# Gated cross-attention, top-4 mixture-of-experts feed-forward and a ternary-weight MLP

A Trainium2 kernel in raw Bass, and a series of changes to it. Each change is traced through the code, then its result is given.

Each engine runs its own instruction stream, and named semaphores are the only order between streams. For eight batches and sixteen heads the tensor engine issues `score_rows` one batch ahead for the row maxima, then `score_cols` for the scores that the scalar engine exponentiates, then `values`; the vector engine takes maxima, normalises and adds residuals. Queries and keys are split into three bf16 parts by the scalar, vector and Pool engines, and the sync engine writes them to DRAM and reads them back stacked. PSUM banks 6 and 7 are shared by transposes, projections and splits: each `take` names the count that ends its own use of a bank, and the next `take` of that bank waits for that count. The expert loop and the ternary MLP follow the attention passes.

## The inputs

The reference program's inputs, by name, type and shape:

~~~text
x: float32 [8, 112, 256]
ctx_2048: float32 [8, 375, 512]
mask_BxS2_if0: int32 [8, 375]
g_xattn: float32 [2]
g_ffn: float32 [2]
L0_xattn_w_qkv: float32 [768, 256]
L0_xattn_w_proj: float32 [256, 256]
L0_xattn_b_proj: float32 [256]
L0_ffn_gate_w: float32 [16, 256]
L0_ffn_ws_in: float32 [256, 256]
L0_ffn_vs_in: float32 [256, 256]
L0_ffn_ws_out: float32 [256, 256]
L0_ffn_e_win: float32 [16, 256, 128]
L0_ffn_e_vin: float32 [16, 256, 128]
L0_ffn_e_wout: float32 [16, 128, 256]
L1_xattn_W_in: float32 [256, 256]
L1_xattn_b_in: float32 [256]
L1_xattn_g_res: float32 [256]
L1_xattn_g_init: float32 [512]
L1_ffn_W1: float32 [1024, 256]
L1_ffn_b1: float32 [1024]
L1_ffn_W2: float32 [256, 1024]
L1_ffn_b2: float32 [256]
~~~

## The kernel

This version passes the check below. Parts that the changes do not touch are left out, as marked.

~~~python
import math
import struct
from contextlib import ExitStack
import concourse.bass as bass
import concourse.mybir as mybir
F32 = mybir.dt.float32
BF16 = mybir.dt.bfloat16
I32 = mybir.dt.int32
ALU = mybir.AluOpType
ACT = mybir.ActivationFunctionType
AX = mybir.AxisListType
B, T, D = 8, 112, 256
S, DC = 375, 512
NH, DH = 16, 16
KEYS = S + T
CH, NCH = 125, 3
KPAD = CH * (NCH + 1)
HALF, HT = 2, 4
W = HT * T
NE, TOPK, HID = 16, 4, 128
NU = NE + 2
H4 = 4 * D
RB = 6 * DH
Q_PART = (0, 0, 0, 1, 1, 2)
K_PART = (0, 1, 2, 0, 1, 0)
LN_EPS = 1e-5
LOGP = -0.001
DT = -math.log(-math.expm1(LOGP))
BCOEF = math.exp(LOGP)
SCORE_ROWS = (0, 1, 4)
NCOMP = 4
EARLY = 7
QB, Q_EPS = 127.0, 1e-5
ONE_PAIR = struct.unpack("f", struct.pack("I", 0x3F803F80))[0]
MAGIC = 1.5 * 2.0 ** 23
def flamingo(nc, x, ctx_in, patch_lens, g_xattn, g_ffn, w_qkv, w_proj, b_proj, gate_w, ws_in, vs_in,
             ws_out, e_win, e_vin, e_wout, w_in, b_in, g_res, g_init, w1, b1, w2, b2, out):
    kscr = nc.dram_tensor("k_parts", (3, D, B, KEYS), BF16, kind="Internal").ap()
    qscr = nc.dram_tensor("q_parts", (3, D, B * T), BF16, kind="Internal").ap()
    cscr = nc.dram_tensor("combine_rows", (NE, B * T), F32, kind="Internal").ap()
    with ExitStack() as stack:
        def sb(name, shape, dt=F32):
            return stack.enter_context(nc.sbuf_tensor(name, shape, dt))
        def sem(name):
            return stack.enter_context(nc.semaphore(name))
        PS = stack.enter_context(nc.psum_tensor("banks", [128, 8, 512], F32))
        def bank(i):
            return PS[:, i, :]
# ... lines 49 to 109 left out
        def cut(region, at, n):
            return region[:, at:at + n]
# ... lines 112 to 144 left out
        in_mrow, cscr_out, y_out = sem("in_mrow"), sem("cscr_out"), sem("y_out")
        names = ("const ones_pad tanh_g gbp_s gb_s wt_pe wt_act wt_dve ln_stats ln_rs ln_x xnt_pe xnt_act xnt_dve "
                 "qk_pe sp_hi sp_r1 sp_mid sp_lo ct_pe v_pad v_pe v_own sq_act rs_pool u_dve xb_pool "
                 "a_pe max_dve mt_pe m_hi m_lo b_pe exp_act av_pe o_act nt_pe as_dve at_pe att_act pj_pe x1_dve "
                 "hin_pe vin_pe silu_act t_dve h_dve out_pe x2_dve gt_pe th_act cmb_dve cT_pe cT_act "
                 "abs_act ws_pe ws_dve tq_dve w1t_pe w12_act w12_dve m_dve cs_pe eq_dve cnt_pe keep_pool dd_dve e_act wdep_dve "
# ... lines 151 to 153 left out
        SPLITS = ([("qk", i) for i in range(4)] + [("ctx", 0), ("ctx", 1), ("ctx", 2)]
                  + [("qk", 4 + i) for i in range(4)] + [("ctx", c) for c in range(3, B)])
        SP_AT = {k: n for n, k in enumerate(SPLITS)}
        WRITES = [2 if kind == "ctx" else 1 if i % 4 < 2 else 3 for kind, i in SPLITS]
        def parts_written(n):
            return parts_out[n % NCOMP], 16 * sum(WRITES[k] for k in range(n % NCOMP, n + 1, NCOMP))
# ... lines 160 to 164 left out
        def l_slot(e, stage):
            at = {"xh": 0, "win": 1, "xq": 2, "w1": 3, "gelu": 4, "hq": 5, "w2": 6, "pre": -1}[stage]
            t, r = divmod(e - 2 - at, 3)
            return t if r == 0 and 0 <= t < HT else None
        def qk_bank(i):
            return (4, 5, 0, 2)[i] if i < 4 else 6 + i % 2
        block = stack.enter_context(nc.Block())
        @block.sync
        def _(sp):
# ... lines 174 to 179 left out
            def load_ctx(c):
                if c >= 3:
                    sp.wait_ge(s["ct_pe"], c - 2)
                    sp.wait_ge(s["v_pad"], c - 2)
                    sp.wait_ge(s["u_dve"], c - 2)
                sp.dma_start(ctxs[0:CH, c % 3, :, :],
                             ctx_in[c].rearrange("(k p) d -> p k d", p=CH)).then_inc(in_ctx[c % 3], 16)
            def write_parts(n):
                kind, i = SPLITS[n]
                sp.wait_ge(s["sp_lo"], n + 1)
                sem_, _ = parts_written(n)
                parts = comp[n % NCOMP]
                if kind == "ctx":
                    for g_ in range(2):
                        sp.dma_start(kscr[:, g_ * 128:(g_ + 1) * 128, i, 0:S].rearrange("a r t -> r a t"),
                                     parts[:, :, g_ * S:(g_ + 1) * S]).then_inc(sem_, 16)
                    return
                h, m = divmod(i, 4)
                src = parts[:, :, 0:W]
                if m < 2:
                    sp.dma_start(qscr[:, m * 128:(m + 1) * 128, h * W:(h + 1) * W].rearrange("a r t -> r a t"), src)\
                        .then_inc(sem_, 16)
                else:
                    for a_ in range(3):
                        sp.dma_start(kscr[a_, (m - 2) * 128:(m - 1) * 128, h * HT:(h + 1) * HT, S:KEYS],
                                     parts[:, a_, 0:W].rearrange("p (b t) -> p b t", b=HT)).then_inc(sem_, 16)
            def read_k(c):
                for n in [SP_AT[("ctx", c)]] + [SP_AT[("qk", 4 * (c // HT) + i)] for i in (2, 3)]:
                    sp.wait_ge(*parts_written(n))
                if c >= 3:
                    sp.wait_ge(s["exp_act"], NH * (c - 2))
                for j, part in enumerate(K_PART):
                    sp.dma_start(kst[j * DH:(j + 1) * DH, c % 3, :, 0:KEYS],
                                 kscr[part, :, c, :].rearrange("(h r) t -> r h t", r=DH)).then_inc(in_kst[c % 3], 16)
            def read_q(h):
                for i in (0, 1):
                    sp.wait_ge(*parts_written(SP_AT[("qk", 4 * h + i)]))
                for j, part in enumerate(Q_PART):
                    sp.dma_start(qst[j * DH:(j + 1) * DH, :, h * W:(h + 1) * W],
                                 qscr[part, :, h * W:(h + 1) * W].rearrange("(h r) t -> r h t", r=DH))\
                        .then_inc(in_qst[h], 16)
            def write_max(b):
                sp.wait_ge(s["m_lo"], b + 1)
                for j in range(2):
                    sp.dma_start(qst[RB + j:RB + j + 1, :, b * T:(b + 1) * T],
                                 mrow[0:NH, b % 2, j, :]).then_inc(in_mrow, 16)
            load_ctx(0)
            load_ctx(1)
            load_x(1)
            load_ctx(2)
            write_parts(0)
            write_parts(1)
            read_q(0)
            write_parts(2)
            write_parts(3)
            write_parts(4)
            read_k(0)
            write_parts(5)
            write_parts(6)
            read_k(1)
            write_max(0)
            read_k(2)
            load_ctx(3)
            for b in range(B):
                if b == 0:
                    write_parts(7)
                    write_parts(8)
                if b + 1 < B:
                    write_max(b + 1)
                if b == 1:
                    read_q(1)
                if b == 0:
                    write_parts(9)
                    write_parts(10)
                if b + 3 < B:
                    write_parts(SP_AT[("ctx", b + 3)])
                if b + 4 < B:
                    load_ctx(b + 4)
                if b + 3 < B:
                    read_k(b + 3)
            def load_ring(i):
                e = i % NU
                r = ring[:, i % 4, :]
                if i >= 4:
                    sp.wait_ge(s["out_pe"], i - 3)
                else:
                    sp.wait_ge(s["wt_act"], 4)
                    sp.wait_ge(s["wt_dve"], 3)
                if e < 2:
                    cols = slice(e * HID, (e + 1) * HID)
                    wi, vi, wo = ws_in[:, cols], vs_in[:, cols], ws_out[e * HID:(e + 1) * HID, :]
                else:
                    wi, vi, wo = e_win[e - 2], e_vin[e - 2], e_wout[e - 2]
                for k, w_ in ((0, wi), (1, vi)):
                    sp.dma_start(r[:, k * 2 * HID:(k + 1) * 2 * HID].rearrange("p (k h) -> p k h", k=2),
                                 w_.rearrange("(k p) h -> p k h", p=128)).then_inc(in_ring[i % 4], 16)
                sp.dma_start(r[:, 4 * HID:6 * HID], wo).then_inc(in_ring[i % 4], 16)
            for i in range(4):
                load_ring(i)
            sp.wait_ge(s["exp_act"], NH * B)
            for h in range(HALF):
                sp.wait_ge(s["cT_act"], h + 1)
                sp.dma_start(cscr[:, h * W:(h + 1) * W], cTs[:, :]).then_inc(cscr_out, 16)
                sp.wait_ge(cscr_out, 16 * (h + 1))
                for e in range(NU):
                    i = h * NU + e
                    if e >= 2:
                        j = h * NE + e - 2
                        if j >= 4:
                            sp.wait_ge(s["h_dve"], j - 3)
                        sp.dma_start(cb[j % 4], cscr[e - 2:e - 1, h * W:(h + 1) * W].broadcast_to([128, W]))\
                            .then_inc(in_cb[j % 4], 16)
                    if i >= 4 - 2 and i + 2 < HALF * NU and i + 2 >= 4:
                        load_ring(i + 2)
                    if i == 1:
                        sp.dma_start(w1s.rearrange("p (i c) -> p i c", i=8),
# ... lines 296 to 303 left out
        def _(pool):
# ... lines 305 to 328 left out
            def ln_rs(k):
                pool.wait_ge(s["ln_stats"], k + 1)
                r = rs[0:T, k % 2]
                link(g.tensor_scalar(r[:, 0, :], mv[0:T, k % 2, :, 1], 1.0, LN_EPS, ALU.mult, ALU.add))
                g.tensor_tensor(r[:, 1, :], r[:, 0, :], mhalf[0:T, :], ALU.pow).then_inc(s["ln_rs"], 1)
            def split(n):
                width = 2 * S if SPLITS[n][0] == "ctx" else W
                pool.wait_ge(s["sp_r1"], n + 1)
                c_ = comp[n % NCOMP]
                if n < EARLY:
                    pool.wait_ge(s["sp_mid"], n + 1)
                else:
                    link(g.tensor_scalar(c_[:, 1, 0:width], r1[:, n % 2, 0:width], 1.0, 0.0, ALU.mult, ALU.add))
                g.tensor_tensor(c_[:, 2, 0:width], r1[:, n % 2, 0:width], c_[:, 1, 0:width],
# ... lines 343 to 379 left out
            for b in range(B):
# ... lines 381 to 383 left out
                if b == 1:
                    pool.wait_ge(s["gbp_s"], 1)
                    pool.wait_ge(s["ln_x"], B)
                    for t in range(B):
                        last = g.tensor_tensor(xs[0:T, t, :], xs[0:T, t, :], gbp[0:T, :], ALU.add)
# ... lines 389 to 432 left out
        def _(act):
# ... lines 434 to 452 left out
            def w_out(half_):
                act.wait_ge(s["wt_pe"], 2 * half_ + 1)
                a.activation(wT[:, 0, 512 * half_:512 * half_ + 512], bank(half_), ACT.Copy).then_inc(s["wt_act"], 1)
            def xnt(k):
                h = k % 2
                act.wait_ge(s["xnt_pe"], 2 * k + 1)
                a.activation(xnT[:, 0, h * W:(h + 1) * W], bank(6)[:, 0:W], ACT.Copy).then_inc(s["xnt_act"], 1)
            def split_hi(n):
                kind, i = SPLITS[n]
                if n >= NCOMP:
                    act.wait_ge(*parts_written(n - NCOMP))
                if kind == "ctx":
                    act.wait_ge(s["ct_pe"], i + 1)
                    a.activation(comp[n % NCOMP][:, 0, :].rearrange("p (g t) -> p g t", g=2), PS[:, 6:8, 0:S],
                                 ACT.Copy).then_inc(s["sp_hi"], 1)
                else:
                    act.wait_ge(s["qk_pe"], i + 1)
                    a.activation(comp[n % NCOMP][:, 0, 0:W], bank(qk_bank(i))[:, 0:W], ACT.Copy,
                                 scale=DH ** -0.5 if i % 4 < 2 else 1.0).then_inc(s["sp_hi"], 1)
            def split_mid(n):
                width = 2 * S if SPLITS[n][0] == "ctx" else W
                act.wait_ge(s["sp_r1"], n + 1)
                a.activation(comp[n % NCOMP][:, 1, 0:width], r1[:, n % 2, 0:width], ACT.Copy).then_inc(s["sp_mid"], 1)
            def v_own(c):
                act.wait_ge(s["v_pe"], c + 1)
                if c >= 2:
                    act.wait_ge(s["av_pe"], NH * (c - 1))
                a.activation(vst[0:T, c % 2, NCH, :, 0:DH], bank(7)[0:T, 0:D].rearrange("p (h d) -> p h d", d=DH),
                             ACT.Copy).then_inc(s["v_own"], 1)
            def square(c):
                act.wait_ge(in_ctx[c % 3], 16 * (c // 3 + 1))
                if c >= 1:
                    act.wait_ge(s["sq_act"], c)
                a.activation(sqj[0:T, :], ctxs[0:T, c % 3, 0, :], ACT.Square,
                             accum_out=ssq[0:T, c:c + 1]).then_inc(s["sq_act"], 1)
# ... lines 488 to 502 left out
            def gate_tanh(h):
                act.wait_ge(s["gt_pe"], h + 1)
                if h:
                    act.wait_ge(s["cmb_dve"], h)
                a.activation(gth[0:T, :, :].rearrange("p t e -> p (t e)"), bank(6)[0:T, 0:HT * NE], ACT.Tanh,
                             scale=0.5).then_inc(s["th_act"], 1)
            def rows_out(h):
                act.wait_ge(s["cT_pe"], h + 1)
                if h:
                    act.wait_ge(cscr_out, 16 * h)
                a.activation(cTs[:, :], bank(7)[0:NE, 0:W], ACT.Copy).then_inc(s["cT_act"], 1)
            w_out(0)
            xnt(0)
            w_out(1)
            load_small()
            for n in range(5):
                split_hi(n)
                if n >= 1:
                    split_mid(n - 1)
            split_mid(4)
            v_own(0)
            square(0)
            for c in (1, 2):
                split_hi(4 + c)
                square(c)
                split_mid(4 + c)
            act.wait_ge(in_small, 16 * 8)
            a.activation(tg[:, :], gates[:, :], ACT.Tanh).then_inc(s["tanh_g"], 1)
            act.wait_ge(s["wt_pe"], 5)
            for k in range(2):
                a.mul(winT[:, k, :], bank(6)[:, k * D:(k + 1) * D], gres[:, k:k + 1]).then_inc(s["wt_act"], 1)
            m_hi(0)
            for b in range(B):
                for h in range(NH):
                    if h == 1 and b >= 1:
                        o_out(b - 1)
                    n = NH * b + h
                    act.wait_ge(s["b_pe"], n + 1)
                    if n >= 4:
                        act.wait_ge(s["av_pe"], n - 3)
                    a.activation(ex[0:CH, n % 4, :], bank(2 + n % 2)[0:CH, 0:W], ACT.Exp).then_inc(s["exp_act"], 1)
                    if h == 4 and b == 0:
                        xnt(1)
                    if h == (6 if b else 5) and b + 1 < B:
                        v_own(b + 1)
                    if h in (7, 11) and b == 0:
                        for n in ((7, 8) if h == 7 else (9, 10)):
                            split_hi(n)
                    if h == 8 and b >= 1:
                        att_out(b - 1)
                    if h == 11 and b + 1 < B:
                        m_hi(b + 1)
                    if h == 13 and b + 3 < B:
                        square(b + 3)
                    if h == 0 and 1 <= b <= B - 3:
                        split_hi(SP_AT[("ctx", b + 2)])
                    if h == 3 and b == 6:
                        xnt(2)
                    if h == 14 and b == 6:
                        gate_tanh(0)
                    if h == 14 and b == 7:
                        rows_out(0)
            o_out(B - 1)
            att_out(B - 1)
            def ternary_out(k):
                act.wait_ge(s["w1t_pe"], 2 * k + 1)
                src = bank(6).bitcast(BF16)
                if k == 0:
                    a.activation(w1T[:, 0, :], src, ACT.Copy).then_inc(s["w12_act"], 1)
                else:
                    a.activation(w2T[:, :, 0:128], src.rearrange("p (k c) -> p k c", k=8), ACT.Copy)\
                        .then_inc(s["w12_act"], 1)
            def xht_out(t):
                act.wait_ge(s["xht_pe"], t + 1)
                a.activation(xhT[t % HT], bank(l_bank("xh", t))[:, 0:2 * T], ACT.Copy).then_inc(s["xht_act"], 1)
            def xqt_out(t):
                act.wait_ge(s["xqt_pe"], t + 1)
                a.activation(xqT[t % HT], bank(l_bank("xq", t)).bitcast(BF16)[:, 0:2 * T], ACT.Copy)\
                    .then_inc(s["xqt_act"], 1)
            def gelu(t):
                act.wait_ge(s["h1_dve"], t + 1)
                a.activation(h1[t % HT][0:T, :], h1[t % HT][0:T, :], ACT.Gelu).then_inc(s["gelu_act"], 1)
            def scale_up(t):
                act.wait_ge(s["s2_dve"], t + 1)
                a.activation(h1[t % HT][0:T, :], h1[t % HT][0:T, :], ACT.Identity, bias=magic[0:T, :],
                             scale=lc[0:T, t % HT, 14:15]).then_inc(s["hr_act"], 1)
            def hqt_out(t):
                act.wait_ge(s["hqt_pe"], t + 1)
                a.activation(hqT[t % HT], bank(l_bank("hq", t)).bitcast(BF16)[:, 0:8 * T], ACT.Copy)\
                    .then_inc(s["hqt_act"], 1)
            for h in range(HALF):
                for e in range(NU):
                    i = h * NU + e
                    act.wait_ge(s["hin_pe"], i + 1)
# ... lines 597 to 599 left out
                    if h == 0:
                        if e == 2:
                            xnt(3)
                        if e == 5:
                            gate_tanh(1)
# ... lines 605 to 613 left out
                        if e == 16:
                            act.wait_ge(s["dd_dve"], 1)
                            a.activation(bm[0:T, :], keep[0:T, :], ACT.Exp, scale=-DT).then_inc(s["e_act"], 1)
                    else:
                        for stage, step in (("xh", xht_out), ("gelu", gelu), ("hq", scale_up), ("xq", xqt_out),
                                            ("hq", hqt_out)):
# ... lines 620 to 627 left out
        def _(pe):
            mm, tr = nc.tensor.matmul, nc.tensor.transpose
            pe.wait_ge(s["const"], 1)
            def w_t(half_):
# ... lines 632 to 634 left out
                for k in range(2):
                    for i in range(4):
                        blk = 4 * half_ + i
                        src = (wq_st[:, blk * D + k * 128:blk * D + (k + 1) * 128] if blk < 6 else
                               ring[:, 2, (blk - 6) * D + k * 128:(blk - 6) * D + (k + 1) * 128])
                        last = tr(bank(2 * k + half_)[:, 128 * i:128 * (i + 1)], src, ident[:, :])
# ... lines 641 to 660 left out
            def ln_t(k):
                h = k % 2
                pe.wait_ge(s["ln_x"], HT * (k + 1))
                take(6, s["xnt_act"], k + 1)
                take(7, s["xnt_dve"], k + 1)
                for c in range(2):
                    for t in range(HT):
                        last = tr(bank(6 + c)[:, t * T:(t + 1) * T], xn[0:T, t, c * 128:(c + 1) * 128],
                                  ident[0:T, 0:T])
                    last.then_inc(s["xnt_pe"], 1)
# ... lines 671 to 673 left out
            def qk(i):
                h, m = divmod(i, 4)
                xnt_ready(h)
                if h == 0:
                    pe.wait_ge(s["wt_act"], 1)
                    pe.wait_ge(s["wt_dve"], 1)
                else:
                    take(qk_bank(i), s["sp_r1"], SP_AT[("qk", i)] + 1)
                for c in range(2):
# ... lines 683 to 696 left out
            def own_v(c):
                take(7, s["v_own"], c + 1)
                for k in range(2):
                    last = mm(bank(7)[0:T, 0:D], xnT[:, k, c * T:(c + 1) * T], wT[:, k, 2 * D:3 * D],
                              start=k == 0, stop=k == 1)
                last.then_inc(s["v_pe"], 1)
# ... lines 703 to 711 left out
            def max_t(b):
                take(7, s["m_lo"], b + 1)
                pe.wait_ge(s["max_dve"], NH * (b + 1))
                tr(bank(7)[0:NH, 0:T], nm[0:T, b % 2, :], ident[0:T, 0:T]).then_inc(s["mt_pe"], 1)
# ... lines 716 to 727 left out
            def values(b, h):
# ... lines 729 to 736 left out
                for c in range(NCH + 1):
                    rows = CH if c < NCH else T
                    last = mm(bank(5)[32 * j:32 * j + 32, i * T:(i + 1) * T], vst[0:rows, b % 2, c, h, :],
                              ex[0:rows, n % 4, c * T:(c + 1) * T], start=c == 0, stop=c == NCH)
                last.then_inc(s["av_pe"], 1)
            def norm_t(b):
                pe.wait_ge(s["o_act"], b + 1)
                take(6, s["as_dve"], b + 1)
                for i in range(4):
                    last = tr(bank(6)[0:T, 128 * i:128 * (i + 1)], osb[:, i * T:(i + 1) * T], ident[:, :])
                last.then_inc(s["nt_pe"], 1)
# ... lines 748 to 753 left out
            def project(b):
                take(6, s["x1_dve"], b + 1)
                for k in range(2):
                    last = mm(bank(6)[0:T, 0:D], attT[:, k * T:(k + 1) * T], wT[:, k, 3 * D:4 * D],
                              start=k == 0, stop=k == 1)
                last.then_inc(s["pj_pe"], 1)
            def gate_logits(h):
                take(6, s["th_act"], h + 1)
                pe.wait_ge(s["wt_dve"], 3)
                xnt_ready(2 + h)
                for t in range(HT):
                    for k in range(2):
                        at = h * W + t * T
                        last = mm(bank(6)[0:T, t * NE:(t + 1) * NE], xnT[:, k, at:at + T], gateT[:, k, :],
                                  start=k == 0, stop=k == 1)
                last.then_inc(s["gt_pe"], 1)
            def combine_t(h):
                take(7, s["cT_act"], h + 1)
                pe.wait_ge(s["cmb_dve"], h + 1)
                for t in range(HT):
                    last = tr(bank(7)[0:NE, t * T:(t + 1) * T], gsg[0:T, t, :], ident[0:T, 0:T])
                last.then_inc(s["cT_pe"], 1)
            w_t(0)
            ln_t(0)
            w_t(1)
            for i in range(4):
                qk(i)
            ctx_t(0)
            pe.wait_ge(s["wt_act"], 2)
            pe.wait_ge(s["wt_dve"], 2)
            own_v(0)
            ctx_t(1)
            ctx_t(2)
            w_in_t()
            pe.wait_ge(s["sp_r1"], 4)
            for h in range(NH):
                score_rows(0, h)
            max_t(0)
            for b in range(B):
                for h in range(NH):
                    if b + 1 < B:
                        for j in range(min(5 * h // 3, NH), min(5 * (h + 1) // 3, NH)):
                            score_rows(b + 1, j)
                    score_cols(b, h)
                    if h >= 2:
                        values(b, h - 2)
                    if h == 2 and b == 0:
                        ln_t(1)
                    if h == 4 and b >= 1:
                        norm_t(b - 1)
                    if h == (5 if b else 3) and b + 1 < B:
                        own_v(b + 1)
                    if h in (5, 10) and b == 0:
                        for i in ((4, 5) if h == 5 else (6, 7)):
                            qk(i)
                    if h == 7 and b >= 1:
                        att_t(b - 1)
                    if h == 10 and b >= 1:
                        project(b - 1)
                    if h == 11 and b + 1 < B:
                        max_t(b + 1)
                    if h == 2 and b == 6:
                        ln_t(2)
                    if h == 13 and b == 6:
                        gate_logits(0)
                    if h == 13 and b == 7:
                        combine_t(0)
                if b + 3 < B:
                    ctx_t(b + 3)
                values(b, NH - 2)
                values(b, NH - 1)
            norm_t(B - 1)
            att_t(B - 1)
            project(B - 1)
            def up(i):
                h = i // NU
                r = ring[:, i % 4, :]
                xnt_ready(2 + h)
                pe.wait_ge(in_ring[i % 4], 48 * (i // 4 + 1))
                if i >= 2:
                    pe.wait_ge(s["t_dve"], i - 1)
                for v, name in ((0, "hin_pe"), (1, "vin_pe")):
                    for k in range(2):
                        last = mm(bank(2 * (i % 2) + v)[:, 0:W], r[:, (2 * v + k) * HID:(2 * v + k + 1) * HID],
                                  xnT[:, k, h * W:(h + 1) * W], start=k == 0, stop=k == 1)
                    last.then_inc(s[name], 1)
            def down(i):
                h, e = divmod(i, NU)
                if e == 0:
                    if h:
                        pe.wait_ge(s["x2_dve"], HT * h)
                if e < 2:
                    pe.wait_ge(s["t_dve"], i + 1)
                else:
                    pe.wait_ge(s["h_dve"], h * NE + e - 1)
                for t in range(HT):
                    last = mm(bank(4 + t // 2)[0:T, (t % 2) * D:(t % 2 + 1) * D], h_sb[i % 2][:, t * T:(t + 1) * T],
                              ring[:, i % 4, 4 * HID:6 * HID], start=e == 0 and t % 2 == 0, stop=e == NU - 1,
                              skip_group_check=True)
# ... lines 853 to 857 left out
            def ternary_t(k):
# ... lines 859 to 861 left out
                for c in range(2):
                    for i in range(8):
                        src = (tq1[:, i * D + c * 128:i * D + (c + 1) * 128] if k == 0 else
                               tq2[:, c * H4 + i * 128:c * H4 + (i + 1) * 128])
                        last = tr(bank(6 + c).bitcast(BF16)[:, i * 128:(i + 1) * 128], src, identb[:, :])
                    last.then_inc(s["w1t_pe"], 1)
            def patch_ends():
                take(6, s["eq_dve"], 1)
                pe.wait_ge(s["m_dve"], 1)
                for c in range(NCH):
                    for k in range(c + 1):
                        last = mm(bank(6)[0:CH, c * B:(c + 1) * B], (tri if k == c else ones)[0:CH, 0:CH],
                                  mskf[0:CH, k * B:(k + 1) * B], start=k == 0, stop=k == c)
                last.then_inc(s["cs_pe"], 1)
# ... lines 876 to 974 left out
        def _(dve):
            v = nc.vector
            steps = [0]
            def link(ins):
                steps[0] += 1
                ins.then_inc(s["step_dve"], 1)
                dve.wait_ge(s["step_dve"], steps[0])
            def ln_stats(k, name="ln_stats"):
                h = k % 2
                for t in range(HT):
                    last = v.bn_stats(stats[0:T, h, t, :], xs[0:T, h * HT + t, :])
                link(last)
                for t in range(HT):
                    last = v.bn_aggr(mv[0:T, h, t, :], stats[0:T, h, t, :])
                last.then_inc(s[name], 1)
                dve.wait_ge(s[name], k + 1 if name == "ln_stats" else h + 1)
            def ln_x(k):
                h = k % 2
                dve.wait_ge(s["ln_rs"], k + 1)
                if k >= 1:
                    dve.wait_ge(s["xnt_pe"], 2 * k)
                for t in range(HT):
                    v.tensor_scalar(xn[0:T, t, :], xs[0:T, h * HT + t, :], mv[0:T, h, t, 0:1], rs[0:T, h, 1, t:t + 1],
                                    ALU.subtract, ALU.mult).then_inc(s["ln_x"], 1)
            def xnt(k):
                h = k % 2
                dve.wait_ge(s["xnt_pe"], 2 * k + 2)
                v.tensor_copy(xnT[:, 1, h * W:(h + 1) * W], bank(7)[:, 0:W]).then_inc(s["xnt_dve"], 1)
            def split_r1(n):
                kind, i = SPLITS[n]
                dve.wait_ge(s["sp_hi"], n + 1)
                if n >= 2:
                    dve.wait_ge(s["sp_lo"], n - 1)
                hi = comp[n % NCOMP][:, 0, :]
                if kind == "ctx":
                    v.tensor_tensor(r1[:, n % 2, :].rearrange("p (g t) -> p g t", g=2), PS[:, 6:8, 0:S],
                                    hi.rearrange("p (g t) -> p g t", g=2), ALU.subtract).then_inc(s["sp_r1"], 1)
                else:
                    v.scalar_tensor_tensor(out=r1[:, n % 2, 0:W], in0=bank(qk_bank(i))[:, 0:W],
                                           scalar=DH ** -0.5 if i % 4 < 2 else 1.0, in1=hi[:, 0:W],
                                           op0=ALU.mult, op1=ALU.subtract).then_inc(s["sp_r1"], 1)
            def patches(c):
                dve.wait_ge(s["rs_pool"], c + 1)
                v.scalar_tensor_tensor(out=u[0:T, c, :], in0=ctxs[0:T, c % 3, 0, 0:D], scalar=rsc[0:T, 1, c:c + 1],
                                       in1=gib[0:T, :], op0=ALU.mult, op1=ALU.mult).then_inc(s["u_dve"], 1)
            def row_max(b, h):
                n = NH * b + h
                dve.wait_ge(s["a_pe"], n + 1)
                if h == 0 and b >= 2:
                    dve.wait_ge(s["mt_pe"], b - 1)
                v.tensor_reduce(nm[0:T, b % 2, h:h + 1], bank(SCORE_ROWS[n % 3])[0:T, 0:KEYS], AX.X, ALU.max,
                                negate=True).then_inc(s["max_dve"], 1)
            def m_lo(b):
                dve.wait_ge(s["m_hi"], b + 1)
                v.tensor_tensor(mrow[0:NH, b % 2, 1, :], bank(7)[0:NH, 0:T], mrow[0:NH, b % 2, 0, :],
                                ALU.subtract).then_inc(s["m_lo"], 1)
            def normalise(b):
                dve.wait_ge(s["nt_pe"], b + 1)
                o = bank(6)[0:T, :].rearrange("p (h d) -> p h d", d=32)
                if b >= 1:
                    dve.wait_ge(s["as_dve"], b)
                link(v.reciprocal(rinv[0:T, :], o[:, :, DH]))
                if b >= 1:
                    dve.wait_ge(s["at_pe"], b)
                v.tensor_tensor(asb[0:T, :, :], o[:, :, 0:DH],
                                rinv[0:T, :].unsqueeze(2).broadcast_to([T, NH, DH]), ALU.mult)\
                    .then_inc(s["as_dve"], 1)
            def residual1(b):
                dve.wait_ge(s["pj_pe"], b + 1)
                dve.wait_ge(s["xb_pool"], 1)
                v.scalar_tensor_tensor(out=xs[0:T, b, :], in0=bank(6)[0:T, 0:D], scalar=tg[0:T, 0:1],
                                       in1=xs[0:T, b, :], op0=ALU.mult, op1=ALU.add).then_inc(s["x1_dve"], 1)
            def gate_weights(h):
                dve.wait_ge(s["th_act"], h + 1)
                dve.wait_ge(s["v_pad"], B)
                dve.wait_ge(s["ct_pe"], B)
                if h:
                    dve.wait_ge(s["cT_pe"], h)
                g_ = gth[0:T, :, :]
                link(v.tensor_scalar(g_, g_, 0.5, 0.5, ALU.mult, ALU.add))
                n = HT * NE * NE
                cmp, eq = ranks[0:T, 0:n], ranks[0:T, n:2 * n]
                for t in range(HT):
                    gj = g_[:, t, :].unsqueeze(1).broadcast_to([T, NE, NE])
                    ge = g_[:, t, :].unsqueeze(2).broadcast_to([T, NE, NE])
                    sl = slice(t * NE * NE, (t + 1) * NE * NE)
                    v.tensor_tensor(cmp[:, sl].rearrange("p (e j) -> p e j", e=NE), gj, ge, ALU.is_gt)
                    last = v.tensor_tensor(eq[:, sl].rearrange("p (e j) -> p e j", e=NE), gj, ge, ALU.is_equal)
                link(last)
                link(v.tensor_tensor(eq.rearrange("p (t n) -> p t n", t=HT), eq.rearrange("p (t n) -> p t n", t=HT),
                                     before[0:T, :, :].rearrange("p e j -> p (e j)").unsqueeze(1)
                                     .broadcast_to([T, HT, NE * NE]), ALU.mult))
                link(v.tensor_tensor(cmp, cmp, eq, ALU.add))
                rk = ranks[0:T, n:n + HT * NE]
                link(v.tensor_reduce(rk, cmp.rearrange("p (a j) -> p a j", j=NE), AX.X, ALU.add))
                flat = gsg[0:T, :, :].rearrange("p t e -> p (t e)")
                link(v.scalar_tensor_tensor(out=flat, in0=rk, scalar=float(TOPK), in1=g_.rearrange("p t e -> p (t e)"),
                                            op0=ALU.is_lt, op1=ALU.mult))
                link(v.tensor_reduce(gsum[0:T, 0, :], gsg[0:T, :, :], AX.X, ALU.add))
                link(v.reciprocal(gsum[0:T, 1, :], gsum[0:T, 0, :]))
                v.tensor_tensor(gsg[0:T, :, :], gsg[0:T, :, :],
                                gsum[0:T, 1, :].unsqueeze(2).broadcast_to([T, HT, NE]), ALU.mult)\
                    .then_inc(s["cmb_dve"], 1)
                dve.wait_ge(s["cmb_dve"], h + 1)
            def w_out(half_):
                dve.wait_ge(s["wt_pe"], 2 * half_ + 2)
                v.tensor_copy(wT[:, 1, 512 * half_:512 * (half_ + 1)], bank(2 + half_)).then_inc(s["wt_dve"], 1)
            v.memset(magic[:, :], MAGIC)
            dve.wait_ge(in_x[0], 16)
            ln_stats(0)
            ln_x(0)
            w_out(0)
            xnt(0)
            w_out(1)
            for n in range(5):
                split_r1(n)
            split_r1(5)
            split_r1(6)
            dve.wait_ge(in_x[1], 16)
            ln_stats(1)
            dve.wait_ge(s["tanh_g"], 1)
            link(v.tensor_scalar(gbp[:, :], gbp[:, :], tg[:, 0:1], None, ALU.mult))
            v.tensor_scalar(gib[:, :], gib[:, :], BCOEF, None, ALU.mult)
            v.tensor_scalar(gbin[:, :], gbin[:, :], tg[:, 1:2], None, ALU.mult)
            v.tensor_scalar(gb2[:, :], gb2[:, :], tg[:, 3:4], None, ALU.mult).then_inc(s["gbp_s"], 1)
            dve.wait_ge(s["gbp_s"], 1)
            for c in range(3):
                patches(c)
            dve.wait_ge(s["wt_pe"], 6)
            v.tensor_copy(gateT[:, :, :], bank(7)[:, 0:2 * NE].rearrange("p (k e) -> p k e", k=2))\
                .then_inc(s["wt_dve"], 1)
            ln_x(1)
            for h in range(NH):
                row_max(0, h)
            m_lo(0)
            for b in range(B):
                for h in range(NH):
                    if b + 1 < B:
                        row_max(b + 1, h)
                    if b == 0 and h == 5:
                        xnt(1)
                    if b == 0 and h == 11:
                        split_r1(7)
                        split_r1(8)
                    if h == 4 and 1 <= b <= B - 3:
                        split_r1(SP_AT[("ctx", b + 2)])
                    if h == 9 and b >= 1:
                        normalise(b - 1)
                    if h == 5 and b == 6:
                        xnt(2)
                    if h == 12 and 1 <= b and b + 2 < B:
                        patches(b + 2)
                if b == 0:
                    split_r1(9)
                    split_r1(10)
                if b >= 1:
                    residual1(b - 1)
                if b + 1 < B:
                    m_lo(b + 1)
                if b == 5:
                    dve.wait_ge(s["x1_dve"], HT)
                    ln_stats(2)
                    ln_x(2)
                if b == 6:
                    gate_weights(0)
            normalise(B - 1)
            residual1(B - 1)
            dve.wait_ge(s["x1_dve"], B)
            ln_stats(3)
            ln_x(3)
            dve.wait_ge(in_mask, 16 * NCH)
            v.tensor_copy(mskf[0:CH, :], msk[0:CH, :]).then_inc(s["m_dve"], 1)
            def ternary():
                dve.wait_ge(s["ws_pe"], 1)
                v.tensor_scalar(wsc[:, 0, :], bank(6)[:, 0:2], 1.0 / (H4 * D), Q_EPS, ALU.mult, ALU.max)\
                    .then_inc(s["ws_dve"], 1)
                dve.wait_ge(s["ws_dve"], 1)
                v.tensor_scalar(wsc[:, 1, :], wsc[:, 0, :], 0.5, None, ALU.mult)
                v.tensor_scalar(wsc[:, 2, :], wsc[:, 0, :], -0.5, None, ALU.mult)
                link(v.tensor_scalar(wsc[:, 3, :], wsc[:, 0, :], -1.0 / QB, None, ALU.mult))
                v.tensor_scalar(wsc[:, 4, 0:1], wsc[:, 3, 0:1], 1.0, None, ALU.mult)
                link(v.tensor_scalar(wsc[:, 4, 1:2], wsc[:, 3, 1:2], tg[:, 3:4], None, ALU.mult))
                for k, (w_, q_) in enumerate(((w1s, tq1), (w2s, tq2))):
                    big = junk[:, k * 1024:(k + 1) * 1024].bitcast(BF16)
                    link(v.tensor_scalar(big, w_, wsc[:, 1, k:k + 1], None, ALU.is_gt))
                    v.scalar_tensor_tensor(out=q_, in0=w_, scalar=wsc[:, 2, k:k + 1], in1=big,
                                           op0=ALU.is_lt, op1=ALU.subtract).then_inc(s["tq_dve"], 1)
            def ternary_out(k):
                dve.wait_ge(s["w1t_pe"], 2 * k + 2)
                src = bank(7).bitcast(BF16)
                if k == 0:
                    v.tensor_copy(w1T[:, 1, :], src).then_inc(s["w12_dve"], 1)
                else:
                    v.tensor_copy(w2T[:, :, 128:256], src.rearrange("p (k c) -> p k c", k=8)).then_inc(s["w12_dve"], 1)
            def ends_at():
                dve.wait_ge(s["cs_pe"], 1)
                i0, i1 = idx[0:CH, 0, :], idx[0:CH, 1, :]
                v.tensor_scalar(i0, bank(6)[0:CH, 0:NCH * B], 1.0, None, ALU.subtract).then_inc(s["eq_dve"], 1)
                dve.wait_ge(s["eq_dve"], 1)
                link(v.tensor_scalar(i1, i0, 0.0, float(T), ALU.is_lt, ALU.mult))
                link(v.tensor_tensor(i0, i0, i1, ALU.add))
                n = NCH * B
# ... lines 1177 to 1192 left out
            def hidden(i):
# ... lines 1194 to 1197 left out
                if shared and i >= 2:
                    dve.wait_ge(s["out_pe"], i - 1)
                dst = h_sb[i % 2] if shared else t_sb[i % 2]
                v.tensor_tensor(dst, bank(2 * (i % 2) + 1)[:, 0:W], silu_sb[i % 2], ALU.mult)\
                    .then_inc(s["t_dve"], 1)
# ... lines 1203 to 1274 left out
            for h in range(HALF):
                for e in range(NU):
                    hidden(h * NU + e)
                    if h == 0:
                        if e == 2:
                            xnt(3)
                        if e == 6:
                            gate_weights(1)
                        if e == 10:
                            ternary()
# ... lines 1285 to 1290 left out
                        if e == 17:
                            depool_weights()
                    else:
                        l_steps(e, ("w2", stage_g), ("win", stage_b), ("gelu", stage_e), ("win", stage_c),
                                ("hq", stage_f), ("pre", stage_a), ("w1", stage_d))
                for t in range(h * HT, (h + 1) * HT):
                    residual2(t)
                dve.wait_ge(s["x2_dve"], HT * (h + 1))
                ln_stats(h, "l_st")
            for step in (stage_a, stage_b, stage_c, stage_d, stage_e, stage_f, stage_g):
                for t in range(HT, B):
                    step(t)
_INS = ['x', 'ctx_2048', 'mask_BxS2_if0', 'g_xattn', 'g_ffn', 'L0_xattn_w_qkv', 'L0_xattn_w_proj', 'L0_xattn_b_proj',
# ... lines 1304 to 1306 left out
def kernel(**inputs):
# ... lines 1308 to 1313 left out
    for name in _INS:
        a = _np.ascontiguousarray(inputs[name])
        arrays[f"in_{name}_dram"] = a
        args.append(nc.dram_tensor(f"in_{name}_dram", a.shape, _mybir.dt.from_np(a.dtype), kind="ExternalInput").ap())
    args.append(nc.dram_tensor("out_0_dram", (B, T, D), F32, kind="ExternalOutput").ap())
# ... lines 1319 to 1322 left out
~~~

## The check

Each version is built for the chip and then run in the instruction-level simulator with its race detector on. The run must end, and the outputs must be finite and agree with the reference within bounds. A version can fail by a data race (a PSUM bank conflict among them), a semaphore race, a deadlock, NaN or inf, wrong values, a read of memory that it has not written, or a refusal by the build. The simulator fills memory that was never written with NaN and refuses most reads of bytes that still belong to an earlier tile.

## Change 1, to the kernel above

This one passes the check and is taken as given; some later changes start from it.

~~~diff
--- before.py
+++ after.py
@@ -246,8 +246,6 @@
                     write_parts(8)
                 if b + 1 < B:
                     write_max(b + 1)
-                if b == 1:
-                    read_q(1)
                 if b == 0:
                     write_parts(9)
                     write_parts(10)
@@ -255,6 +253,8 @@
                     write_parts(SP_AT[("ctx", b + 3)])
                 if b + 4 < B:
                     load_ctx(b + 4)
+                if b == 1:
+                    read_q(1)
                 if b + 3 < B:
                     read_k(b + 3)
             def load_ring(i):
@@ -556,7 +556,7 @@
                         square(b + 3)
                     if h == 0 and 1 <= b <= B - 3:
                         split_hi(SP_AT[("ctx", b + 2)])
-                    if h == 3 and b == 6:
+                    if h == 14 and b == 5:
                         xnt(2)
                     if h == 14 and b == 6:
                         gate_tanh(0)
@@ -812,7 +812,7 @@
                         project(b - 1)
                     if h == 11 and b + 1 < B:
                         max_t(b + 1)
-                    if h == 2 and b == 6:
+                    if h == 13 and b == 5:
                         ln_t(2)
                     if h == 13 and b == 6:
                         gate_logits(0)
@@ -1118,10 +1118,13 @@
                         split_r1(8)
                     if h == 4 and 1 <= b <= B - 3:
                         split_r1(SP_AT[("ctx", b + 2)])
+                    if h == 5 and b == 5:
+                        dve.wait_ge(s["x1_dve"], HT)
+                        ln_stats(2)
                     if h == 9 and b >= 1:
                         normalise(b - 1)
-                    if h == 5 and b == 6:
-                        xnt(2)
+                    if h == 8 and b == 5:
+                        ln_x(2)
                     if h == 12 and 1 <= b and b + 2 < B:
                         patches(b + 2)
                 if b == 0:
@@ -1132,9 +1135,7 @@
                 if b + 1 < B:
                     m_lo(b + 1)
                 if b == 5:
-                    dve.wait_ge(s["x1_dve"], HT)
-                    ln_stats(2)
-                    ln_x(2)
+                    xnt(2)
                 if b == 6:
                     gate_weights(0)
             normalise(B - 1)
~~~

## Change 2, on top of change 1

~~~diff
--- before.py
+++ after.py
@@ -234,11 +234,10 @@
             write_parts(3)
             write_parts(4)
             read_k(0)
-            write_parts(5)
-            write_parts(6)
-            read_k(1)
+            for c in (1, 2):
+                write_parts(4 + c)
+                read_k(c)
             write_max(0)
-            read_k(2)
             load_ctx(3)
             for b in range(B):
                 if b == 0:
@@ -253,7 +252,7 @@
                     write_parts(SP_AT[("ctx", b + 3)])
                 if b + 4 < B:
                     load_ctx(b + 4)
-                if b == 1:
+                if b == 0:
                     read_q(1)
                 if b + 3 < B:
                     read_k(b + 3)
@@ -801,7 +800,7 @@
                         ln_t(1)
                     if h == 4 and b >= 1:
                         norm_t(b - 1)
-                    if h == (5 if b else 3) and b + 1 < B:
+                    if h == 5 and b + 1 < B:
                         own_v(b + 1)
                     if h in (5, 10) and b == 0:
                         for i in ((4, 5) if h == 5 else (6, 7)):
@@ -1113,7 +1112,7 @@
                         row_max(b + 1, h)
                     if b == 0 and h == 5:
                         xnt(1)
-                    if b == 0 and h == 11:
+                    if b == 0 and h == 9:
                         split_r1(7)
                         split_r1(8)
                     if h == 4 and 1 <= b <= B - 3:
~~~

The change pairs each early `write_parts` with its `read_k`, issues `read_q(1)` at `b == 0`, moves `own_v(1)` to head 5, and moves `split_r1(7)` and `split_r1(8)` to head 9. Two things are to be checked: whether `sp_hi` can reach 9 with `max_dve` stopped after `row_max(1, 9)`, and whether bank 7 passes from `own_v(1)` to `qk(5)` through a `v_own` count that arrives.

`row_max(1, 9)` is n = 25, leaves `max_dve` at 26, and needs `score_rows(1, 9)`, issued at head 5. Rows go to `SCORE_ROWS[n % 3]`, so n = 28 reuses the bank of n = 25 and needs no later maximum. That is `score_rows(1, 12)`, issued at head 7 ahead of `score_cols(0, 7)`. `b_pe` thus reaches 8, and the exponential of head 7 needs `av_pe` 4 from `values(0, 3)` at head 5. `split_hi(7)` and `split_hi(8)` follow it and need `qk_pe` 5 and 6, from head 5, plus the writes of splits 3 and 4, issued long before. `sp_hi` reaches 9.

For bank 7, `own_v(1)` waits for `xnt_dve` 2; `xnt(1)` follows `row_max(1, 5)`, whose rows are issued at head 3. The exponential of head 5 needs `score_cols(0, 5)`, ahead of `own_v(1)` in that head. `v_own(1)` then raises `v_own` to 2, and `qk(5)` proceeds.

On the sync queue, `read_k(1)`, `read_k(2)` and `read_q(1)` wait only for part writes issued ahead of them.

Verdict: it passes the check.

Result: the version passed the check.

## Change 3, on top of change 2

~~~diff
--- before.py
+++ after.py
@@ -555,7 +555,7 @@
                         square(b + 3)
                     if h == 0 and 1 <= b <= B - 3:
                         split_hi(SP_AT[("ctx", b + 2)])
-                    if h == 14 and b == 5:
+                    if h == 3 and b == 6:
                         xnt(2)
                     if h == 14 and b == 6:
                         gate_tanh(0)
@@ -800,7 +800,7 @@
                         ln_t(1)
                     if h == 4 and b >= 1:
                         norm_t(b - 1)
-                    if h == 5 and b + 1 < B:
+                    if h == (5 if b else 3) and b + 1 < B:
                         own_v(b + 1)
                     if h in (5, 10) and b == 0:
                         for i in ((4, 5) if h == 5 else (6, 7)):
~~~

The change moves the scalar engine's `xnt(2)` from head 14 of `b == 5` to head 3 of `b == 6`, and `own_v(1)` from head 5 back to head 3. Two things are to be checked: whether `xnt(2)` reads bank 6 before `norm_t(5)` overwrites it, and whether the `xnt_dve` count that `own_v(1)` needs for bank 7 depends only on `score_rows` already issued.

`ln_t(2)` at head 13 of `b == 5` takes bank 6 until `xnt_act` 3. The next printed taker is `norm_t(5)` at head 4 of `b == 6`; `ctx_t(b + 3)` is not called at `b == 5`. The scalar `xnt(2)` follows the exponential n = 99, which needs `b_pe` 100 from `score_cols(6, 3)` at head 3 and `av_pe` 96 from `values(5, 15)`. The exponential n = 95 that `values(5, 15)` reads stands ahead of `xnt(2)`. The copy thus runs, and `norm_t(5)` writes only after `xnt_act` 3.

`own_v(1)` at head 3 takes bank 7 from `ln_t(1)` and waits for `xnt_dve` 2. The vector engine's `xnt(1)` follows `row_max(1, 5)`, which needs `a_pe` 22. That is `score_rows(1, 5)`, the one row issued at head 3, before `own_v(1)`; its bank was last used by n = 18, read by `row_max(1, 2)`. `xnt(1)` also needs `xnt_pe` 4, from `ln_t(1)` at head 2. Every count is raised by work already issued, so bank 7 is handed over.

Verdict: it passes the check.

Result: the version passed the check.

## Change 4, on top of change 1

~~~diff
--- before.py
+++ after.py
@@ -556,7 +556,7 @@
                         square(b + 3)
                     if h == 0 and 1 <= b <= B - 3:
                         split_hi(SP_AT[("ctx", b + 2)])
-                    if h == 14 and b == 5:
+                    if h == 3 and b == 6:
                         xnt(2)
                     if h == 14 and b == 6:
                         gate_tanh(0)
~~~

The change moves the scalar engine's `xnt(2)` from head 14 of `b == 5` to head 3 of `b == 6`, leaving `ln_t(2)` and the vector engine's `xnt(2)` in place. Two things are to be checked: whether every exponential before `xnt(2)` can run without bank 6 being released, and whether bank 6 stays untouched from `ln_t(2)` until `xnt_act` reaches 3.

Ahead of `xnt(2)` the scalar engine now also runs the exponentials n = 95 to 99. They need `b_pe` 96 to 100, from `score_cols(5, 15)` and `score_cols(6, 0)` to `score_cols(6, 3)`, and `av_pe` 92 to 96, ending with `values(5, 15)`. All of these are issued by head 3 of `b == 6`, and `exp_act` 96 for `values(5, 15)` comes from n = 95. The tensor engine's first wait for `xnt_act` 3 is the `take` of `norm_t(5)` at head 4. The vector `xnt(2)` gets `xnt_pe` 6 from `ln_t(2)` in `b == 5`, so `row_max(7, h)` keeps freeing the row banks. None of these exponentials needs bank 6 released.

`ln_t(2)` calls `take(6, s["xnt_act"], k + 1)` with 3. After it, `norm_t(5)`, `att_t(5)` at head 7, `project(5)` at head 10 and `gate_logits(0)` at head 13 take bank 6 in that order; `ctx_t(b + 3)` stops after `b == 4`, and `qk` uses the bank only in `b == 0`. `xnt(2)` increments on the copy itself, so `norm_t(5)` cannot write before the bank is read.

Verdict: it passes the check.

Result: the version passed the check.
